# A change to a kernel

A Trainium2 kernel in raw Bass. Each change is traced through the code before it is run; then its result is given, and at the end why.

## The inputs

The reference program's inputs, by name, type and shape:

~~~text
x: float32 [128, 128, 2048]
cond_128: float32 [128, 128]
fside_S_0: float32 [128]
L0_cond_W0: float32 [128, 128]
L0_cond_b0: float32 [128]
L0_cond_W1: float32 [128, 128]
L0_cond_b1: float32 [128]
L0_cond_W2: float32 [128, 8]
L0_cond_b2: float32 [8]
L0_cond_weight: float32 [8, 128, 128, 1]
L0_cond_bias_k: float32 [8, 128]
L1_cond_weight: float32 [128, 32, 9]
L1_cond_c_weight: float32 [128, 128]
L2_cond_W0: float32 [128, 128]
L2_cond_b0: float32 [128]
L2_cond_W1: float32 [128, 128]
L2_cond_b1: float32 [128]
L2_cond_W2: float32 [128, 8]
L2_cond_b2: float32 [8]
L2_cond_weight: float32 [8, 128, 128, 1]
L2_cond_bias_k: float32 [8, 128]
L3_cond_weight: float32 [128, 32, 9]
L3_cond_c_weight: float32 [128, 128]
~~~

## The kernel

This version passes the check below. Parts that the changes do not touch are left out, as marked.

~~~python
import concourse.bass as bass
from concourse import mybir
from contextlib import ExitStack
def build_cond_resid(nc, x, small, mix_w, mix_b, conv_w, consts, scratch, out):
    fp32 = mybir.dt.float32
    f32r = mybir.dt.float32r
    ALU = mybir.AluOpType
    ACT = mybir.ActivationFunctionType
    AX_X = mybir.AxisListType.X
    B, C, T = x.shape
    PH = 4
    G = 4
    CG = C // G
    N = T // PH
    OFF = 3
    K = mix_b.shape[0]
    NL = 4
    HALO = N + 2
    SHIFTS = OFF * PH
    HIGH, LOW = 0, 1
    MIXES, CONVS = (0, 2), (1, 3)
    FIRST = 5 * 128 + 4 + 4 * K
    COLUMN, WIDTH = (0, 1, G + 1, G + 2), (1, G, 1, G)
    ctx = ExitStack()
    with ctx:
        def sb(name, shape, dt=fp32):
            return ctx.enter_context(nc.sbuf_tensor(name, shape, dt))
        def sem(name):
            return ctx.enter_context(nc.semaphore(name))
        x_t = sb("x_t", [128, G, N])
        xp = sb("xp", [128, 2, G, N], f32r)
        y1 = sb("y1", [128, 2, PH, HALO], f32r)
        y2 = sb("y2", [128, 2, G, N], f32r)
# ... lines 34 to 37 left out
        mix_sb = {l: sb(f"mix_sb{l}", [128, C, K + 1]) for l in MIXES}
        prod = {l: sb(f"prod{l}", [128, C, K + 1]) for l in MIXES}
        m_sum = {l: sb(f"m_sum{l}", [128, C]) for l in MIXES}
        m_own = {l: sb(f"m_own{l}", [128, 2, C], f32r) for l in MIXES}
        m_parts = {l: sb(f"m_parts{l}", [128, G, 2, C], f32r) for l in MIXES}
        bias = [sb(f"bias{l}", [128, WIDTH[l]]) for l in range(NL)]
        conv_raw = {l: sb(f"conv_raw{l}", [128, SHIFTS * 128]) for l in CONVS}
        conv_parts = {l: sb(f"conv_parts{l}", [128, 2, SHIFTS, 128], f32r) for l in CONVS}
        bias_table = sb("bias_table", [128, B, sum(WIDTH)])
        att_table = sb("att_table", [128, B, len(MIXES), K + 1])
        ps = ctx.enter_context(nc.psum_tensor("ps", [128, 8, N], fp32))
        consts_sb = sb("consts_sb", [128, 160])
        ident = consts_sb[:, 0:128]
        ident_g = consts_sb[:, 128:160]
        def flat(tile, pattern):
            return tile[:].rearrange(f"lane {pattern} -> lane ({pattern})")
        room = sb("room", [128, small.shape[1]])
# ... lines 55 to 65 left out
        emb_sb = part_of([128, B])
        mlp_w_sb = part_of([128, 4, 128])
        mlp_b_sb = part_of([128, 4])
        w2_sb = part_of([128, 2, K])
        b2_sb = part_of([128, 2, K])
        assert taken[0] == FIRST
        ctx_w_sb = part_of([128, 2, G, 128])
        side_sb = part_of([128, G])
        assert taken[0] == small.shape[1]
        mix_b_sb = sb("mix_b_sb", [K, 2, 128])
        hidden0 = sb("hidden0", [128, 2, B])
        hidden1 = sb("hidden1", [128, 2, B])
        att_sb = sb("att_sb", [128, 2, K])
        att_t = sb("att_t", [K, 2, B])
# ... lines 80 to 83 left out
        first_in, ctx_in, mix_b_in = sem("first_in"), sem("ctx_in"), sem("mix_b_in")
        mix_in = {l: sem(f"mix_in{l}") for l in MIXES}
        conv_in = {l: sem(f"conv_in{l}") for l in CONVS}
        hid0_mm, ctx_mm, hid1_mm = sem("hid0_mm"), sem("ctx_mm"), sem("hid1_mm")
        logit_mm, att_mm, att_t_mm, mix_b_mm = sem("logit_mm"), sem("att_mm"), sem("att_t_mm"), sem("mix_b_mm")
        hid0_set, hid1_set, expo_set = sem("hid0_set"), sem("hid1_set"), sem("expo_set")
        conv_high_set, mix_b_read = sem("conv_high_set"), sem("mix_b_read")
        table_act, table_dve = sem("table_act"), sem("table_dve")
        dve_chain = sem("dve_chain")
        logits_set, ctx_read, att_set = sem("logits_set"), sem("ctx_read"), sem("att_set")
        att_t_set = sem("att_t_set")
        conv_ident_set, conv_set = sem("conv_ident_set"), sem("conv_set")
        scaled = {l: sem(f"scaled{l}") for l in MIXES}
        summed = {l: sem(f"summed{l}") for l in MIXES}
        own_high = {l: sem(f"own_high{l}") for l in MIXES}
        own_set = {l: sem(f"own_set{l}") for l in MIXES}
        stored = {l: sem(f"stored{l}") for l in MIXES}
        spare_set, ones_set, zeros_set = sem("spare_set"), sem("ones_set"), sem("zeros_set")
        x_in = sem("x_in")
        m_in = {l: sem(f"m_in{l}") for l in (0, 2)}
        shuffled = [sem(f"shuffled{p}") for p in range(PH)]
        out_done = sem("out_done")
        mm = [sem(f"mm{l}") for l in range(NL)]
        x_high_set, x_low_set = sem("x_high_set"), sem("x_low_set")
# ... lines 108 to 113 left out
        def steps(step):
            for i in range(-1, 3):
                step(i, False)
        def last_steps(step):
            for i in range(B - 2, B + 2):
                step(i, False)
        def has(i, inner, lag):
            return inner or 0 <= i - lag < B
        def nth(j, k):
            return 4 * j + k + 1
        def is_last(i):
            return i - 2 == B - 1
        def by_phase(q):
            return ps[:, q, :].rearrange("c (m p) -> c p m", p=PH)
        def last_out(g, p):
            return flat(x_t, "g n")[CG * g:CG * (g + 1), :].rearrange("c (n p) -> c p n", p=PH)[:, p, :]
        def segment(part, q):
            return y1[:, part, :, 1 + q * (N // PH):1 + (q + 1) * (N // PH)]
        block = ctx.enter_context(nc.Block())
        @block.sync
        def _(sp):
            def load_x(j):
                for q in range(G):
                    sp.dma_start(x_t[CG * q:CG * (q + 1)],
                                 x[j].rearrange("(g c) (q n) -> q c g n", g=G, q=G)[q]).then_inc(x_in, 16)
            def store_matrix(layer, j):
                sp.wait_ge(own_set[layer], j + 1)
                sp.dma_start(scratch[layer // 2][bass.ds(j, 1)].rearrange("s c w o -> (s c) (w o)"),
                             flat(m_own[layer], "w o").bitcast(fp32)).then_inc(stored[layer], 16)
            def load_matrix(layer, j, first):
                if not first and layer == 0:
                    sp.wait_ge(mm[layer], 4 * j)
                sp.wait_ge(stored[layer], 16 * (j + 1))
                if not first and layer == 2:
                    sp.wait_ge(mm[layer], 4 * j)
                for q in range(G):
                    sp.dma_start(m_parts[layer][CG * q:CG * (q + 1)].rearrange("c g w o -> c g (w o)").bitcast(fp32),
                                 scratch[layer // 2][bass.ds(j, 1)].rearrange("s (g c) w o -> (s c) g (w o)", g=G)).then_inc(m_in[layer], 16)
            sp.dma_start(room[:, 0:FIRST], small[:, 0:FIRST]).then_inc(first_in, 16)
            sp.dma_start(consts_sb[:], consts).then_inc(first_in, 16)
            load_x(0)
            sp.dma_start(conv_raw[1][:], conv_w[0]).then_inc(conv_in[1], 16)
            sp.dma_start(mix_sb[0][:], mix_w[0]).then_inc(mix_in[0], 16)
            sp.dma_start(mix_b_sb[:], mix_b).then_inc(mix_b_in, 16)
            sp.dma_start(room[:, FIRST:], small[:, FIRST:]).then_inc(ctx_in, 16)
            sp.dma_start(mix_sb[2][:], mix_w[1]).then_inc(mix_in[2], 16)
            sp.dma_start(conv_raw[3][:], conv_w[1]).then_inc(conv_in[3], 16)
            store_matrix(0, 0)
            def step(i, inner):
                if has(i, inner, 1) and (inner or i > 1):
                    load_matrix(2, i - 1, False)
                if has(i, inner, -1):
                    load_matrix(0, i + 1, not inner and i == -1)
                if has(i, inner, 3):
                    sp.wait_ge(in_time_set, 4 * (i - 2))
                    sp.dma_start(out[i - 3], o_t[:]).then_inc(out_done, 16)
                if not inner and i == -1:
                    sp.wait_ge(x_low_set, 4)
                    load_x(1)
                if not inner and i == 0:
                    store_matrix(2, 0)
                    load_matrix(2, 0, True)
                if has(i, inner, -2):
                    store_matrix(0, i + 2)
                if has(i, inner, 2) and (inner or not is_last(i)):
                    for g in range(G // 2):
                        sp.wait_ge(phases_set, nth(i - 2, g))
                        for p in range(PH):
                            sp.dma_start(o_ch[CG * g:CG * (g + 1), p, :], o_ph[CG * p:CG * (p + 1), g, :]).then_inc(shuffled[p], 16)
                if has(i, inner, 0) and (inner or i != 0):
                    store_matrix(2, i)
                if has(i, inner, -2) and (inner or i != -1):
                    sp.wait_ge(x_low_set, 4 * (i + 2))
                    load_x(i + 2)
                if not inner and is_last(i):
                    for g in range(G):
                        sp.wait_ge(out_act, 2 * (g + 1))
                        sp.wait_ge(out_dve, 2 * (g + 1))
                        sp.dma_start(out[i - 2][CG * g:CG * (g + 1)],
                                     flat(x_t, "g n")[CG * g:CG * (g + 1)]).then_inc(out_done, 16)
            steps(step)
            with sp.Fori(3, B - 2) as i:
                step(i, True)
            last_steps(step)
            sp.wait_ge(out_done, 16 * (B - 1 + G))
        @block.tensor
        def _(pe):
            pe.wait_ge(first_in, 32)
            for l in range(2):
                nc.tensor.matmul(ps[:, l, 0:B], mlp_w_sb[:, 2 * l, :], emb_sb, start=True, stop=True).then_inc(hid0_mm, 1)
            for l in range(2):
                pe.wait_ge(hid0_set, l + 1)
                nc.tensor.matmul(ps[:, 2 + l, 0:B], mlp_w_sb[:, 2 * l + 1, :], hidden0[:, l, :], start=True, stop=True).then_inc(hid1_mm, 1)
            for l in range(2):
                pe.wait_ge(hid1_set, l + 1)
                nc.tensor.matmul(ps[:, 4 + l, 0:K], hidden1[:, l, :], w2_sb[:, l, :], start=True, stop=True).then_inc(logit_mm, 1)
            for l in range(2):
                pe.wait_ge(att_set, l + 1)
                for k in range(K):
                    last = nc.tensor.matmul(ps[:, 6 - 2 * l + k // 4, k % 4 * B:(k % 4 + 1) * B],
                                            att_sb[:, l, k:k + 1].broadcast_to([128, 128]), ident, start=True, stop=True)
                    if k % 4 == 3:
                        last.then_inc(att_mm, 1)
            for l in range(2):
                nc.tensor.matmul(ps[0:K, l, 0:B], att_sb[:, l, :], ident, start=True, stop=True).then_inc(att_t_mm, 1)
            def keep_busy(bank, times):
                for _ in range(times):
                    nc.tensor.matmul(ps[:, bank, :], xp[:, HIGH, 0, 0:128], xp[:, HIGH, 0, :], start=True, stop=True)
            pe.wait_ge(mix_b_in, 16)
            for l in range(2):
                pe.wait_ge(att_t_set, l + 1)
                nc.tensor.matmul(ps[:, 2 + l, 0:B], mix_b_sb[:, l, :], att_t[:, l, :], start=True, stop=True).then_inc(mix_b_mm, 1)
            pe.wait_ge(ctx_in, 16)
            pe.wait_ge(table_act, 1)
            pe.wait_ge(table_dve, 1)
            for l in range(2):
                for g in range(G):
                    last = nc.tensor.matmul(ps[:, 6 + l, g * B:(g + 1) * B], ctx_w_sb[:, l, g, :], emb_sb, start=True, stop=True)
                last.then_inc(ctx_mm, 1)
            pe.wait_ge(x_high_set, 1)
            keep_busy(0, 10)
            pe.wait_ge(mix_b_read, 2)
            PASSES = ((HIGH, HIGH), (HIGH, LOW), (LOW, HIGH))
            MIX, CONV = G * len(PASSES), SHIFTS * len(PASSES)
            ROUNDS = 2 * (MIX + CONV)
            LAG = 3
            def mix(layer, j, t, k, src, wait_src, wait_bank):
                rows = slice(CG * t, CG * (t + 1))
                g, n = divmod(k, len(PASSES))
                m, a = PASSES[n]
                if t == 0 and k == 0:
                    pe.wait_ge(m_in[layer], 16 * G * (j + 1))
                if t == 0 and n == 0:
                    pe.wait_ge(wait_src, nth(j, g))
                if k == 0:
                    wait_bank(t)
                ins = nc.tensor.matmul(ps[:, t, :], m_parts[layer][rows, g, m, :], src[rows, a, g, :],
                                       start=(k == 0), stop=(k == MIX - 1))
                if k == MIX - 1:
                    ins.then_inc(mm[layer], 1)
            def conv(layer, j, t, k, src, wait_src, wait_bank):
                rows = slice(CG * t, CG * (t + 1))
                s, n = divmod(k, len(PASSES))
                p_in, q = divmod(s, OFF)
                w, a = PASSES[n]
                if t == 0 and n == 0 and q == 0:
                    wait_src(p_in)
                if k == 0:
                    wait_bank(t)
                ins = nc.tensor.matmul(ps[:, 4 + t, :], conv_parts[layer][rows, w, PH * q + p_in, :], src[rows, a, p_in, q:q + N],
                                       start=(k == 0), stop=(k == CONV - 1))
                if k == CONV - 1:
                    ins.then_inc(mm[layer], 1)
            def tile_round(i, inner, t, r):
# ... lines 268 to 271 left out
                def free3(g):
                    if last:
                        pe.wait_ge(low_set[1], nth(i - 1, g))
                    elif before:
                        pe.wait_ge(phases_set, nth(i - 3, g))
                def free2(p):
                    if now:
                        pe.wait_ge(low_set[0], nth(i, p))
                    elif last:
                        pe.wait_ge(low_set[2], nth(i - 2, p))
                def free1(g):
                    if before:
                        pe.wait_ge(phases_set, nth(i - 2, g))
                    elif last:
                        pe.wait_ge(low_set[1], nth(i - 1, g))
                def ready3(p):
                    if p == 0 and not inner and i == 2:
                        pe.wait_ge(conv_set, 2)
                    pe.wait_ge(low_set[2], nth(i - 2, p))
                def ready1(p):
                    if p == 0:
                        if not inner and i == 0:
                            pe.wait_ge(zeros_set, 1)
                            pe.wait_ge(conv_set, 1)
                            pe.wait_ge(table_act, 2)
                            pe.wait_ge(table_dve, 2)
                            pe.wait_ge(ctx_read, 2)
                        pe.wait_ge(low_set[0], nth(i, G - 1))
                if r < MIX:
                    if now:
                        mix(0, i, t, r, xp, x_low_set, free0)
                elif r < MIX + CONV:
                    if before:
                        conv(3, i - 2, t, r - MIX, y3, ready3, free3)
# ... lines 306 to 310 left out
            def step(i, inner):
                if not inner and i == 0:
                    for r in range(MIX):
                        for t in range(G):
                            tile_round(0, False, t, r)
                for r in range(ROUNDS):
                    for t in range(G):
                        own = r - LAG * t
                        if not inner and i == 0 and own < MIX:
                            continue
                        if own >= 0:
                            tile_round(i, inner, t, own)
                        elif inner or i >= 0:
                            tile_round(i - 1, inner, t, own + ROUNDS)
# ... lines 325 to 329 left out
        def _(act):
# ... lines 331 to 333 left out
            for l in range(2):
                act.wait_ge(hid0_mm, l + 1)
                nc.scalar.activation(hidden0[:, l, :], ps[:, l, 0:B], ACT.Gelu, bias=mlp_b_sb[:, 2 * l:2 * l + 1]).then_inc(hid0_set, 1)
            for l in range(2):
                act.wait_ge(hid1_mm, l + 1)
                nc.scalar.activation(hidden1[:, l, :], ps[:, 2 + l, 0:B], ACT.Gelu,
                                     bias=mlp_b_sb[:, 2 * l + 1:2 * l + 2]).then_inc(hid1_set, 1)
            for l in range(2):
                act.wait_ge(logits_set, l + 1)
                nc.scalar.activation(expo[:, l, :], logits[:, l, :], ACT.Exp, bias=neg_max[:, l:l + 1],
                                     accum_out=total[:, l:l + 1]).then_inc(expo_set, 1)
            def conv_high_part(layer):
                act.wait_ge(conv_ident_set, layer // 2 + 1)
                nc.scalar.copy(flat(conv_parts[layer], "w s m")[:, 0:SHIFTS * 128], conv_raw[layer][:]).then_inc(conv_high_set, 1)
            def att_rows(l):
                act.wait_ge(att_mm, 2 * l + 1)
                nc.scalar.copy(att_table[:, :, l, 0:4].rearrange("c j k -> c k j"),
                               ps[:, 6 - 2 * l, :].rearrange("c (k j) -> c k j", k=4)).then_inc(table_act, 1)
            def x_high(j, first):
                act.wait_ge(x_in, 16 * G * (j + 1))
                if not first:
                    act.wait_ge(mm[0], 4 * j)
                for g in range(G):
                    nc.scalar.copy(xp[:, HIGH, g, :], x_t[:, g, :]).then_inc(x_high_set, 1)
            att_rows(0)
            x_high(0, True)
            conv_high_part(1)
            att_rows(1)
            for l in range(2):
                act.wait_ge(mix_b_mm, l + 1)
                nc.scalar.copy(bias_table[:, :, COLUMN[2 * l]], ps[:, 2 + l, 0:B]).then_inc(mix_b_read, 1)
            for l in range(2):
                act.wait_ge(ctx_mm, l + 1)
                for g in range(G):
                    last = nc.scalar.activation(bias_table[:, :, COLUMN[2 * l + 1] + g], ps[:, 6 + l, g * B:(g + 1) * B],
                                                ACT.Identity, bias=side_sb[:, g:g + 1])
                last.then_inc(ctx_read, 1)
            def high(layer, j, k, dst, src, first):
                act.wait_ge(mm[layer], nth(j, k))
                if k == 0:
                    act.wait_ge(bias_set[layer], j + 1)
                    if not first:
                        act.wait_ge(mm[layer + 1], 4 * j)
                nc.scalar.activation(dst, src, ACT.Identity,
                                     bias=bias[layer][:, k % WIDTH[layer]:k % WIDTH[layer] + 1]).then_inc(high_set[layer], 1)
            def step(i, inner):
                now, last, before = has(i, inner, 0), has(i, inner, 1), has(i, inner, 2)
                if last:
                    for g in range(G):
                        high(1, i - 1, g, y2[:, HIGH, g, :], ps[:, 4 + g, :], not inner and i == 1)
                if now:
                    for q in range(G):
                        high(0, i, q, segment(HIGH, q), by_phase(q), not inner and i == 0)
                if now and has(i, inner, -1):
                    x_high(i + 1, False)
                if before:
                    final = not inner and is_last(i)
                    for g in range(G):
                        act.wait_ge(mm[3], nth(i - 2, g))
                        if g == 0:
                            act.wait_ge(bias_set[3], i - 1)
                            if final:
                                act.wait_ge(x_low_set, 4 * B)
                            elif inner or i > 2:
                                for p in range(PH):
                                    act.wait_ge(shuffled[p], 16 * G * (i - 2))
                        if final:
                            for p in range(2):
                                rows = slice(CG * p, CG * (p + 1))
                                nc.scalar.activation(last_out(g, p), ps[rows, 4 + g, :], ACT.Identity,
                                                     bias=bias[3][rows, g:g + 1]).then_inc(out_act, 1)
                        else:
                            nc.scalar.activation(o_ph[:, g, :], ps[:, 4 + g, :], ACT.Identity,
                                                 bias=bias[3][:, g:g + 1]).then_inc(phases_set, 1)
                if not inner and i == 0:
                    conv_high_part(3)
                if last:
                    for p in range(PH):
                        high(2, i - 1, p, y3[:, HIGH, p, 1:N + 1], ps[:, p, :], not inner and i == 1)
                if before and (inner or not is_last(i)):
                    act.wait_ge(phases_set, 4 * (i - 1))
                    if inner or i > 2:
                        act.wait_ge(in_time_set, 4 * (i - 2))
                    for g in range(G // 2, G):
                        for p in range(PH):
                            act.dma_start(o_ch[CG * g:CG * (g + 1), p, :], o_ph[CG * p:CG * (p + 1), g, :]).then_inc(shuffled[p], 16)
            steps(step)
            with act.Fori(3, B - 2) as i:
# ... lines 422 to 424 left out
        def _(dve):
            chained = [0]
            def chain(ins):
                chained[0] += 1
                ins.then_inc(dve_chain, 1)
                dve.wait_ge(dve_chain, chained[0])
            def conv_identity(layer):
                dve.wait_ge(conv_in[layer], 16)
                shifts = conv_raw[layer][:].rearrange("p (s m) -> p s m", s=SHIFTS)
                for p in range(PH):
                    own = shifts[:, PH + p, CG * p:CG * (p + 1)]
                    last = nc.vector.tensor_tensor(own, own, ident_g, ALU.add)
                last.then_inc(conv_ident_set, 1)
            def conv_low_part(layer):
                dve.wait_ge(conv_high_set, layer // 2 + 1)
                parts = flat(conv_parts[layer], "w s m")
                nc.vector.tensor_tensor(parts[:, SHIFTS * 128:], conv_raw[layer][:], parts[:, 0:SHIFTS * 128].bitcast(fp32),
                                        ALU.subtract).then_inc(conv_set, 1)
            def att_rows(l):
                dve.wait_ge(att_mm, 2 * l + 2)
                nc.vector.tensor_copy(att_table[:, :, l, 4:K].rearrange("c j k -> c k j"),
                                      ps[:, 7 - 2 * l, :].rearrange("c (k j) -> c k j", k=4)).then_inc(table_dve, 1)
            def matrix(layer, j, first):
                l = layer // 2
                if first:
                    dve.wait_ge(mix_in[layer], 16)
                    dve.wait_ge(ones_set, 1)
                    dve.wait_ge(table_act, l + 1)
                    dve.wait_ge(table_dve, l + 1)
                if not first:
                    dve.wait_ge(summed[layer], j)
                nc.vector.tensor_tensor(prod[layer][:], mix_sb[layer][:],
                                        att_table[:, bass.ds(j, 1), l, :].broadcast_to([128, C, K + 1]),
                                        ALU.mult).then_inc(scaled[layer], 1)
                dve.wait_ge(scaled[layer], j + 1)
                nc.vector.tensor_reduce(m_sum[layer][:], prod[layer][:], AX_X, ALU.add).then_inc(summed[layer], 1)
                dve.wait_ge(summed[layer], j + 1)
                if not first:
                    dve.wait_ge(stored[layer], 16 * j)
                nc.vector.tensor_copy(m_own[layer][:, HIGH], m_sum[layer][:]).then_inc(own_high[layer], 1)
                dve.wait_ge(own_high[layer], j + 1)
                nc.vector.tensor_tensor(m_own[layer][:, LOW], m_sum[layer][:], m_own[layer][:, HIGH].bitcast(fp32),
                                        ALU.subtract).then_inc(own_set[layer], 1)
            dve.wait_ge(first_in, 32)
            for l in range(2):
                dve.wait_ge(logit_mm, l + 1)
                chain(nc.vector.tensor_tensor(logits[:, l, :], ps[:, 4 + l, 0:K], b2_sb[:, l, :], ALU.add))
                chain(nc.vector.reduce_max(top[:, l:l + 1], logits[:, l, :], AX_X))
                nc.vector.tensor_scalar(neg_max[:, l:l + 1], top[:, l:l + 1], -1.0, None, ALU.mult).then_inc(logits_set, 1)
            for l in range(2):
                dve.wait_ge(expo_set, l + 1)
                chain(nc.vector.reciprocal(inv[:, l:l + 1], total[:, l:l + 1]))
                nc.vector.tensor_scalar(att_sb[:, l, :], expo[:, l, :], inv[:, l:l + 1], None, ALU.mult).then_inc(att_set, 1)
            att_rows(0)
            matrix(0, 0, True)
            for l in range(2):
                dve.wait_ge(att_t_mm, l + 1)
                nc.vector.tensor_copy(att_t[:, l, :], ps[0:K, l, 0:B]).then_inc(att_t_set, 1)
            conv_identity(1)
            att_rows(1)
            matrix(0, 1, False)
            conv_low_part(1)
            def low(layer, j, k, dst, src, high):
                dve.wait_ge(high_set[layer], nth(j, k))
                nc.vector.scalar_tensor_tensor(out=dst, in0=src, scalar=bias[layer][:, k % WIDTH[layer]:k % WIDTH[layer] + 1],
                                               in1=high.bitcast(fp32), op0=ALU.add, op1=ALU.subtract).then_inc(low_set[layer], 1)
            def step(i, inner):
                now, last = has(i, inner, 0), has(i, inner, 1)
                if last:
                    for g in range(G):
                        low(1, i - 1, g, y2[:, LOW, g, :], ps[:, 4 + g, :], y2[:, HIGH, g, :])
                if now:
                    for q in range(G):
                        low(0, i, q, segment(LOW, q), by_phase(q), segment(HIGH, q))
                if not inner and i == 0:
                    matrix(2, 0, True)
                if now and has(i, inner, -2):
                    matrix(0, i + 2, False)
                if now and (inner or i != 0):
                    matrix(2, i, False)
                if not inner and is_last(i):
                    dve.wait_ge(bias_set[3], B)
                    dve.wait_ge(x_low_set, 4 * B)
                    for g in range(G):
                        dve.wait_ge(mm[3], nth(i - 2, g))
                        for p in range(2, PH):
                            rows = slice(CG * p, CG * (p + 1))
                            nc.vector.tensor_scalar(last_out(g, p), ps[rows, 4 + g, :], bias[3][rows, g:g + 1], None,
                                                    ALU.add).then_inc(out_dve, 1)
                if last:
                    for p in range(PH):
                        low(2, i - 1, p, y3[:, LOW, p, 1:N + 1], ps[:, p, :], y3[:, HIGH, p, 1:N + 1])
# ... lines 517 to 520 left out
        @block.gpsimd
        def _(pool):
            nc.gpsimd.memset(spare[:], 0.0).then_inc(spare_set, 1)
            nc.gpsimd.memset(att_table[:, :, :, K:K + 1], 1.0).then_inc(ones_set, 1)
            for beside in (y1, y3):
                last = nc.gpsimd.memset(beside[:, :, :, 0:HALO:HALO - 1].bitcast(fp32), 0.0)
            last.then_inc(zeros_set, 1)
            def conv_identity(layer):
                pool.wait_ge(conv_in[layer], 16)
                shifts = conv_raw[layer][:].rearrange("p (s m) -> p s m", s=SHIFTS)
                for p in range(PH):
                    own = shifts[:, PH + p, CG * p:CG * (p + 1)]
                    last = nc.gpsimd.tensor_tensor(own, own, ident_g, ALU.add)
                last.then_inc(conv_ident_set, 1)
            def conv_low_part(layer):
                pool.wait_ge(conv_high_set, layer // 2 + 1)
                parts = flat(conv_parts[layer], "w s m")
                nc.gpsimd.tensor_tensor(parts[:, SHIFTS * 128:], conv_raw[layer][:], parts[:, 0:SHIFTS * 128].bitcast(fp32),
                                        ALU.subtract).then_inc(conv_set, 1)
            def set_bias(layer, j):
                nc.gpsimd.tensor_copy(bias[layer][:], bias_table[:, bass.ds(j, 1), COLUMN[layer]:COLUMN[layer] + WIDTH[layer]].rearrange("c j g -> c (j g)")).then_inc(bias_set[layer], 1)
            def x_low(j):
                for g in range(G):
                    pool.wait_ge(x_high_set, nth(j, g))
                    nc.gpsimd.tensor_tensor(xp[:, LOW, g, :], x_t[:, g, :], xp[:, HIGH, g, :].bitcast(fp32),
                                            ALU.subtract).then_inc(x_low_set, 1)
            def in_time(j):
                ov = o_t[:].rearrange("c (n p) -> c p n", p=PH)
                for p in range(PH):
                    nc.gpsimd.tensor_copy(ov[:, p, :], o_ch[:, p, :]).then_inc(in_time_set, 1)
            def step(i, inner):
                now, last, before = has(i, inner, 0), has(i, inner, 1), has(i, inner, 2)
                if now and last:
                    pool.wait_ge(low_set[1], 4 * i)
                    set_bias(1, i)
                if now and (inner or i + 1 < B):
                    pool.wait_ge(low_set[0], 4 * (i + 1))
                    set_bias(0, i + 1)
                if now and has(i, inner, -1):
                    x_low(i + 1)
                if not inner and i == 0:
                    conv_low_part(3)
                if before and (inner or i - 1 < B):
                    pool.wait_ge(phases_set, 4 * (i - 1))
                    set_bias(3, i - 1)
                if before and (inner or not is_last(i)):
                    if inner or i > 2:
                        pool.wait_ge(out_done, 16 * (i - 2))
                    for p in range(PH):
                        pool.wait_ge(shuffled[p], 16 * G * (i - 1))
                if last and (inner or i < B):
                    pool.wait_ge(low_set[2], 4 * i)
                    set_bias(2, i)
                if before and (inner or not is_last(i)):
                    in_time(i - 2)
            pool.wait_ge(first_in, 32)
            x_low(0)
            pool.wait_ge(mix_b_read, 2)
            pool.wait_ge(ctx_read, 2)
            for layer in range(NL):
                set_bias(layer, 0)
            conv_identity(3)
            steps(step)
            with pool.Fori(3, B - 2) as i:
                step(i, True)
            last_steps(step)
def kernel(x, cond_128, fside_S_0, **weights):
# ... lines 588 to 593 left out
    B, C, T = x.shape
    K = w["L0_cond_bias_k"].shape[0]
    G, PH, SHIFTS = 4, 4, 12
    CG = C // G
    TAPS = w["L1_cond_weight"].shape[2]
# ... lines 599 to 633 left out
    aps = {name: nc.dram_tensor(name, a.shape, mybir.dt.from_np(a.dtype), kind="ExternalInput").ap()
           for name, a in arrays.items()}
    scratch = nc.dram_tensor("mixed", (2, B, C, 2, C), mybir.dt.float32, kind="Internal").ap()
    out = nc.dram_tensor("out", (B, C, T), mybir.dt.float32, kind="ExternalOutput").ap()
# ... lines 638 to 641 left out
~~~

## The check

Each version is built for the chip and then run in the instruction-level simulator with its race detector on. The run must end, and the outputs must be finite and agree with the reference within bounds. A version can fail by a data race, a semaphore race, a deadlock, NaN or inf, wrong values, a read of memory that it has not written, or a refusal by the build. The simulator fills memory that was never written with NaN and refuses most reads of bytes that still belong to an earlier tile.

## Change 1, to the kernel above

~~~diff
--- before.py
+++ after.py
@@ -45,6 +45,8 @@
         conv_parts = {l: sb(f"conv_parts{l}", [128, 2, SHIFTS, 128], f32r) for l in CONVS}
         bias_table = sb("bias_table", [128, B, sum(WIDTH)])
         att_table = sb("att_table", [128, B, len(MIXES), K + 1])
+        att_first = sb("att_first", [128, len(MIXES), K + 1])
+        spread = sb("spread", [128, 128], f32r)
         ps = ctx.enter_context(nc.psum_tensor("ps", [128, 8, N], fp32))
         consts_sb = sb("consts_sb", [128, 160])
         ident = consts_sb[:, 0:128]
@@ -98,6 +100,10 @@
         own_high = {l: sem(f"own_high{l}") for l in MIXES}
         own_set = {l: sem(f"own_set{l}") for l in MIXES}
         stored = {l: sem(f"stored{l}") for l in MIXES}
+        att_first_mm, att_first_set = sem("att_first_mm"), sem("att_first_set")
+        spread_set, spread_mm = sem("spread_set"), sem("spread_mm")
+        spread_act, spread_dve = sem("spread_act"), sem("spread_dve")
+        filler_set = sem("filler_set")
         spare_set, ones_set, zeros_set = sem("spare_set"), sem("ones_set"), sem("zeros_set")
         x_in = sem("x_in")
         m_in = {l: sem(f"m_in{l}") for l in (0, 2)}
@@ -141,29 +147,32 @@
                 sp.dma_start(scratch[layer // 2][bass.ds(j, 1)].rearrange("s c w o -> (s c) (w o)"),
                              flat(m_own[layer], "w o").bitcast(fp32)).then_inc(stored[layer], 16)
             def load_matrix(layer, j, first):
-                if not first and layer == 0:
+                if layer == 0:
                     sp.wait_ge(mm[layer], 4 * j)
-                sp.wait_ge(stored[layer], 16 * (j + 1))
-                if not first and layer == 2:
-                    sp.wait_ge(mm[layer], 4 * j)
+                    sp.wait_ge(stored[layer], 16 * j)
+                else:
+                    sp.wait_ge(stored[layer], 16 * (j + 1))
+                    if not first:
+                        sp.wait_ge(mm[layer], 4 * j)
                 for q in range(G):
                     sp.dma_start(m_parts[layer][CG * q:CG * (q + 1)].rearrange("c g w o -> c g (w o)").bitcast(fp32),
                                  scratch[layer // 2][bass.ds(j, 1)].rearrange("s (g c) w o -> (s c) g (w o)", g=G)).then_inc(m_in[layer], 16)
             sp.dma_start(room[:, 0:FIRST], small[:, 0:FIRST]).then_inc(first_in, 16)
             sp.dma_start(consts_sb[:], consts).then_inc(first_in, 16)
+            sp.dma_start(mix_b_sb[:], mix_b).then_inc(mix_b_in, 16)
+            sp.dma_start(mix_sb[0][:], mix_w[0]).then_inc(mix_in[0], 16)
             load_x(0)
             sp.dma_start(conv_raw[1][:], conv_w[0]).then_inc(conv_in[1], 16)
-            sp.dma_start(mix_sb[0][:], mix_w[0]).then_inc(mix_in[0], 16)
-            sp.dma_start(mix_b_sb[:], mix_b).then_inc(mix_b_in, 16)
             sp.dma_start(room[:, FIRST:], small[:, FIRST:]).then_inc(ctx_in, 16)
             sp.dma_start(mix_sb[2][:], mix_w[1]).then_inc(mix_in[2], 16)
             sp.dma_start(conv_raw[3][:], conv_w[1]).then_inc(conv_in[3], 16)
-            store_matrix(0, 0)
             def step(i, inner):
                 if has(i, inner, 1) and (inner or i > 1):
                     load_matrix(2, i - 1, False)
-                if has(i, inner, -1):
-                    load_matrix(0, i + 1, not inner and i == -1)
+                if not inner and i in (0, 1):
+                    store_matrix(0, i + 1)
+                if has(i, inner, 0) and has(i, inner, -1):
+                    load_matrix(0, i + 1, False)
                 if has(i, inner, 3):
                     sp.wait_ge(in_time_set, 4 * (i - 2))
                     sp.dma_start(out[i - 3], o_t[:]).then_inc(out_done, 16)
@@ -173,7 +182,7 @@
                 if not inner and i == 0:
                     store_matrix(2, 0)
                     load_matrix(2, 0, True)
-                if has(i, inner, -2):
+                if has(i, inner, -2) and (inner or i > 0):
                     store_matrix(0, i + 2)
                 if has(i, inner, 2) and (inner or not is_last(i)):
                     for g in range(G // 2):
@@ -198,51 +207,72 @@
             sp.wait_ge(out_done, 16 * (B - 1 + G))
         @block.tensor
         def _(pe):
-            pe.wait_ge(first_in, 32)
-            for l in range(2):
-                nc.tensor.matmul(ps[:, l, 0:B], mlp_w_sb[:, 2 * l, :], emb_sb, start=True, stop=True).then_inc(hid0_mm, 1)
-            for l in range(2):
-                pe.wait_ge(hid0_set, l + 1)
-                nc.tensor.matmul(ps[:, 2 + l, 0:B], mlp_w_sb[:, 2 * l + 1, :], hidden0[:, l, :], start=True, stop=True).then_inc(hid1_mm, 1)
-            for l in range(2):
-                pe.wait_ge(hid1_set, l + 1)
-                nc.tensor.matmul(ps[:, 4 + l, 0:K], hidden1[:, l, :], w2_sb[:, l, :], start=True, stop=True).then_inc(logit_mm, 1)
-            for l in range(2):
-                pe.wait_ge(att_set, l + 1)
+            def keep_busy(times):
+                for _ in range(times):
+                    nc.tensor.matmul(ps[:, 7, :], y2[:, HIGH, 0, 0:128], y2[:, HIGH, 0, :], start=True, stop=True)
+            def att_to_all(l):
                 for k in range(K):
                     last = nc.tensor.matmul(ps[:, 6 - 2 * l + k // 4, k % 4 * B:(k % 4 + 1) * B],
                                             att_sb[:, l, k:k + 1].broadcast_to([128, 128]), ident, start=True, stop=True)
                     if k % 4 == 3:
                         last.then_inc(att_mm, 1)
+            pe.wait_ge(filler_set, 1)
+            keep_busy(7)
+            pe.wait_ge(first_in, 32)
+            for l in range(2):
+                nc.tensor.matmul(ps[:, l, 0:B], mlp_w_sb[:, 2 * l, :], emb_sb, start=True, stop=True).then_inc(hid0_mm, 1)
+            keep_busy(1)
+            for l in range(2):
+                pe.wait_ge(hid0_set, l + 1)
+                nc.tensor.matmul(ps[:, 2 + l, 0:B], mlp_w_sb[:, 2 * l + 1, :], hidden0[:, l, :], start=True, stop=True).then_inc(hid1_mm, 1)
+            keep_busy(1)
+            for l in range(2):
+                pe.wait_ge(hid1_set, l + 1)
+                nc.tensor.matmul(ps[:, 4 + l, 0:K], hidden1[:, l, :], w2_sb[:, l, :], start=True, stop=True).then_inc(logit_mm, 1)
+            keep_busy(3)
+            for l in range(2):
+                pe.wait_ge(att_set, l + 1)
+                nc.tensor.matmul(ps[:, 2 + l, 0:K], ident[:, 0:1].broadcast_to([128, 128]), att_sb[:, l, :],
+                                 start=True, stop=True).then_inc(att_first_mm, 1)
             for l in range(2):
                 nc.tensor.matmul(ps[0:K, l, 0:B], att_sb[:, l, :], ident, start=True, stop=True).then_inc(att_t_mm, 1)
-            def keep_busy(bank, times):
-                for _ in range(times):
-                    nc.tensor.matmul(ps[:, bank, :], xp[:, HIGH, 0, 0:128], xp[:, HIGH, 0, :], start=True, stop=True)
+            att_to_all(0)
             pe.wait_ge(mix_b_in, 16)
             for l in range(2):
                 pe.wait_ge(att_t_set, l + 1)
-                nc.tensor.matmul(ps[:, 2 + l, 0:B], mix_b_sb[:, l, :], att_t[:, l, :], start=True, stop=True).then_inc(mix_b_mm, 1)
-            pe.wait_ge(ctx_in, 16)
-            pe.wait_ge(table_act, 1)
-            pe.wait_ge(table_dve, 1)
-            for l in range(2):
-                for g in range(G):
-                    last = nc.tensor.matmul(ps[:, 6 + l, g * B:(g + 1) * B], ctx_w_sb[:, l, g, :], emb_sb, start=True, stop=True)
-                last.then_inc(ctx_mm, 1)
-            pe.wait_ge(x_high_set, 1)
-            keep_busy(0, 10)
+                nc.tensor.matmul(ps[:, 2 + l, B:2 * B], mix_b_sb[:, l, :], att_t[:, l, :], start=True, stop=True).then_inc(mix_b_mm, 1)
+            att_to_all(1)
+            pe.wait_ge(spread_set, 1)
+            pe.wait_ge(own_set[0], 1)
+            for g in range(G):
+                rows = slice(CG * g, CG * (g + 1))
+                nc.tensor.matmul(ps[:, g, N // 2:], spread[rows, :], flat(m_own[0], "w o")[rows, :],
+                                 start=True, stop=True).then_inc(spread_mm, 1)
+            def side_bias():
+                pe.wait_ge(ctx_in, 16)
+                pe.wait_ge(table_act, 1)
+                pe.wait_ge(table_dve, 1)
+                for l in range(2):
+                    for g in range(G):
+                        last = nc.tensor.matmul(ps[:, 6 + l, g * B:(g + 1) * B], ctx_w_sb[:, l, g, :], emb_sb, start=True, stop=True)
+                    last.then_inc(ctx_mm, 1)
             pe.wait_ge(mix_b_read, 2)
             PASSES = ((HIGH, HIGH), (HIGH, LOW), (LOW, HIGH))
             MIX, CONV = G * len(PASSES), SHIFTS * len(PASSES)
             ROUNDS = 2 * (MIX + CONV)
             LAG = 3
-            def mix(layer, j, t, k, src, wait_src, wait_bank):
+            def mix(layer, j, t, k, src, wait_src, wait_bank, first=False):
                 rows = slice(CG * t, CG * (t + 1))
                 g, n = divmod(k, len(PASSES))
                 m, a = PASSES[n]
                 if t == 0 and k == 0:
-                    pe.wait_ge(m_in[layer], 16 * G * (j + 1))
+                    if layer == 2:
+                        pe.wait_ge(m_in[layer], 16 * G * (j + 1))
+                    elif first:
+                        pe.wait_ge(spread_act, 1)
+                        pe.wait_ge(spread_dve, 1)
+                    else:
+                        pe.wait_ge(m_in[layer], 16 * G * j)
                 if t == 0 and n == 0:
                     pe.wait_ge(wait_src, nth(j, g))
                 if k == 0:
@@ -284,6 +314,10 @@
                         pe.wait_ge(phases_set, nth(i - 2, g))
                     elif last:
                         pe.wait_ge(low_set[1], nth(i - 1, g))
+                    elif g < 2:
+                        pe.wait_ge(table_act, 2 + g)
+                    else:
+                        pe.wait_ge(ctx_read, g - 1)
                 def ready3(p):
                     if p == 0 and not inner and i == 2:
                         pe.wait_ge(conv_set, 2)
@@ -293,13 +327,10 @@
                         if not inner and i == 0:
                             pe.wait_ge(zeros_set, 1)
                             pe.wait_ge(conv_set, 1)
-                            pe.wait_ge(table_act, 2)
-                            pe.wait_ge(table_dve, 2)
-                            pe.wait_ge(ctx_read, 2)
                         pe.wait_ge(low_set[0], nth(i, G - 1))
                 if r < MIX:
                     if now:
-                        mix(0, i, t, r, xp, x_low_set, free0)
+                        mix(0, i, t, r, xp, x_low_set, free0, not inner and i == 0)
                 elif r < MIX + CONV:
                     if before:
                         conv(3, i - 2, t, r - MIX, y3, ready3, free3)
@@ -313,6 +344,7 @@
                     for r in range(MIX):
                         for t in range(G):
                             tile_round(0, False, t, r)
+                    side_bias()
                 for r in range(ROUNDS):
                     for t in range(G):
                         own = r - LAG * t
@@ -345,29 +377,35 @@
             def conv_high_part(layer):
                 act.wait_ge(conv_ident_set, layer // 2 + 1)
                 nc.scalar.copy(flat(conv_parts[layer], "w s m")[:, 0:SHIFTS * 128], conv_raw[layer][:]).then_inc(conv_high_set, 1)
-            def att_rows(l):
-                act.wait_ge(att_mm, 2 * l + 1)
-                nc.scalar.copy(att_table[:, :, l, 0:4].rearrange("c j k -> c k j"),
-                               ps[:, 6 - 2 * l, :].rearrange("c (k j) -> c k j", k=4)).then_inc(table_act, 1)
+            def att_rows(bank, l, half):
+                act.wait_ge(att_mm, 2 * l + half + 1)
+                nc.scalar.copy(att_table[:, :, l, 4 * half:4 * half + 4].rearrange("c j k -> c k j"),
+                               ps[:, bank, :].rearrange("c (k j) -> c k j", k=4)).then_inc(table_act, 1)
             def x_high(j, first):
                 act.wait_ge(x_in, 16 * G * (j + 1))
                 if not first:
                     act.wait_ge(mm[0], 4 * j)
                 for g in range(G):
                     nc.scalar.copy(xp[:, HIGH, g, :], x_t[:, g, :]).then_inc(x_high_set, 1)
-            att_rows(0)
+            def side_bias():
+                for l in range(2):
+                    act.wait_ge(ctx_mm, l + 1)
+                    for g in range(G):
+                        last = nc.scalar.activation(bias_table[:, :, COLUMN[2 * l + 1] + g], ps[:, 6 + l, g * B:(g + 1) * B],
+                                                    ACT.Identity, bias=side_sb[:, g:g + 1])
+                    last.then_inc(ctx_read, 1)
+            for l in range(2):
+                act.wait_ge(att_t_mm, l + 1)
+                nc.scalar.copy(att_t[:, l, :], ps[0:K, l, 0:B]).then_inc(att_t_set, 1)
+            att_rows(6, 0, 0)
+            for l in range(2):
+                act.wait_ge(mix_b_mm, l + 1)
+                nc.scalar.copy(bias_table[:, :, COLUMN[2 * l]], ps[:, 2 + l, B:2 * B]).then_inc(mix_b_read, 1)
             x_high(0, True)
+            act.wait_ge(spread_mm, 2)
+            nc.scalar.copy(m_parts[0][:, 0:2].rearrange("c g w o -> c g (w o)"), ps[:, 0:2, N // 2:]).then_inc(spread_act, 1)
             conv_high_part(1)
-            att_rows(1)
-            for l in range(2):
-                act.wait_ge(mix_b_mm, l + 1)
-                nc.scalar.copy(bias_table[:, :, COLUMN[2 * l]], ps[:, 2 + l, 0:B]).then_inc(mix_b_read, 1)
-            for l in range(2):
-                act.wait_ge(ctx_mm, l + 1)
-                for g in range(G):
-                    last = nc.scalar.activation(bias_table[:, :, COLUMN[2 * l + 1] + g], ps[:, 6 + l, g * B:(g + 1) * B],
-                                                ACT.Identity, bias=side_sb[:, g:g + 1])
-                last.then_inc(ctx_read, 1)
+            att_rows(4, 1, 0)
             def high(layer, j, k, dst, src, first):
                 act.wait_ge(mm[layer], nth(j, k))
                 if k == 0:
@@ -384,6 +422,9 @@
                 if now:
                     for q in range(G):
                         high(0, i, q, segment(HIGH, q), by_phase(q), not inner and i == 0)
+                if not inner and i == 0:
+                    att_rows(5, 1, 1)
+                    side_bias()
                 if now and has(i, inner, -1):
                     x_high(i + 1, False)
                 if before:
@@ -428,44 +469,47 @@
                 chained[0] += 1
                 ins.then_inc(dve_chain, 1)
                 dve.wait_ge(dve_chain, chained[0])
-            def conv_identity(layer):
-                dve.wait_ge(conv_in[layer], 16)
-                shifts = conv_raw[layer][:].rearrange("p (s m) -> p s m", s=SHIFTS)
-                for p in range(PH):
-                    own = shifts[:, PH + p, CG * p:CG * (p + 1)]
-                    last = nc.vector.tensor_tensor(own, own, ident_g, ALU.add)
-                last.then_inc(conv_ident_set, 1)
             def conv_low_part(layer):
                 dve.wait_ge(conv_high_set, layer // 2 + 1)
                 parts = flat(conv_parts[layer], "w s m")
                 nc.vector.tensor_tensor(parts[:, SHIFTS * 128:], conv_raw[layer][:], parts[:, 0:SHIFTS * 128].bitcast(fp32),
                                         ALU.subtract).then_inc(conv_set, 1)
-            def att_rows(l):
-                dve.wait_ge(att_mm, 2 * l + 2)
-                nc.vector.tensor_copy(att_table[:, :, l, 4:K].rearrange("c j k -> c k j"),
-                                      ps[:, 7 - 2 * l, :].rearrange("c (k j) -> c k j", k=4)).then_inc(table_dve, 1)
-            def matrix(layer, j, first):
+            def att_rows(bank, l, half):
+                dve.wait_ge(att_mm, 2 * l + half + 1)
+                nc.vector.tensor_copy(att_table[:, :, l, 4 * half:4 * half + 4].rearrange("c j k -> c k j"),
+                                      ps[:, bank, :].rearrange("c (k j) -> c k j", k=4)).then_inc(table_dve, 1)
+            def att_of_first(l):
+                dve.wait_ge(att_first_mm, l + 1)
+                nc.vector.tensor_copy(att_first[:, l, 0:K], ps[:, 2 + l, 0:K]).then_inc(att_first_set, 1)
+            def matrix(layer, j, first=False, second=False):
                 l = layer // 2
                 if first:
                     dve.wait_ge(mix_in[layer], 16)
                     dve.wait_ge(ones_set, 1)
-                    dve.wait_ge(table_act, l + 1)
-                    dve.wait_ge(table_dve, l + 1)
-                if not first:
+                    dve.wait_ge(att_first_set, l + 1)
+                    att = att_first[:, l:l + 1, :]
+                else:
                     dve.wait_ge(summed[layer], j)
-                nc.vector.tensor_tensor(prod[layer][:], mix_sb[layer][:],
-                                        att_table[:, bass.ds(j, 1), l, :].broadcast_to([128, C, K + 1]),
+                    att = att_table[:, bass.ds(j, 1), l, :]
+                nc.vector.tensor_tensor(prod[layer][:], mix_sb[layer][:], att.broadcast_to([128, C, K + 1]),
                                         ALU.mult).then_inc(scaled[layer], 1)
                 dve.wait_ge(scaled[layer], j + 1)
                 nc.vector.tensor_reduce(m_sum[layer][:], prod[layer][:], AX_X, ALU.add).then_inc(summed[layer], 1)
                 dve.wait_ge(summed[layer], j + 1)
-                if not first:
+                if layer == 0 and second:
+                    dve.wait_ge(spread_mm, G)
+                elif layer == 0 and not first:
+                    dve.wait_ge(stored[layer], 16 * (j - 1))
+                elif not first:
                     dve.wait_ge(stored[layer], 16 * j)
                 nc.vector.tensor_copy(m_own[layer][:, HIGH], m_sum[layer][:]).then_inc(own_high[layer], 1)
                 dve.wait_ge(own_high[layer], j + 1)
                 nc.vector.tensor_tensor(m_own[layer][:, LOW], m_sum[layer][:], m_own[layer][:, HIGH].bitcast(fp32),
                                         ALU.subtract).then_inc(own_set[layer], 1)
+            nc.vector.memset(y2[:, HIGH, 0, :].bitcast(fp32), 0.0).then_inc(filler_set, 1)
             dve.wait_ge(first_in, 32)
+            nc.vector.tensor_copy(spread[:].rearrange("c (t o) -> c t o", t=G),
+                                  ident_g.rearrange("c (t o) -> c t o", t=1).broadcast_to([128, G, CG])).then_inc(spread_set, 1)
             for l in range(2):
                 dve.wait_ge(logit_mm, l + 1)
                 chain(nc.vector.tensor_tensor(logits[:, l, :], ps[:, 4 + l, 0:K], b2_sb[:, l, :], ALU.add))
@@ -475,14 +519,17 @@
                 dve.wait_ge(expo_set, l + 1)
                 chain(nc.vector.reciprocal(inv[:, l:l + 1], total[:, l:l + 1]))
                 nc.vector.tensor_scalar(att_sb[:, l, :], expo[:, l, :], inv[:, l:l + 1], None, ALU.mult).then_inc(att_set, 1)
-            att_rows(0)
-            matrix(0, 0, True)
-            for l in range(2):
-                dve.wait_ge(att_t_mm, l + 1)
-                nc.vector.tensor_copy(att_t[:, l, :], ps[0:K, l, 0:B]).then_inc(att_t_set, 1)
-            conv_identity(1)
-            att_rows(1)
-            matrix(0, 1, False)
+            for l in range(2):
+                att_of_first(l)
+            matrix(0, 0, first=True)
+            for g in range(G):
+                if g == 1:
+                    dve.wait_ge(spread_mm, G)
+                    nc.vector.tensor_copy(m_parts[0][:, 2:4].rearrange("c g w o -> c g (w o)"), ps[:, 2:4, N // 2:]).then_inc(spread_dve, 1)
+                dve.wait_ge(x_high_set, g + 1)
+                nc.vector.tensor_tensor(xp[:, LOW, g, :], x_t[:, g, :], xp[:, HIGH, g, :].bitcast(fp32),
+                                        ALU.subtract).then_inc(x_low_set, 1)
+            att_rows(7, 0, 1)
             conv_low_part(1)
             def low(layer, j, k, dst, src, high):
                 dve.wait_ge(high_set[layer], nth(j, k))
@@ -497,11 +544,17 @@
                     for q in range(G):
                         low(0, i, q, segment(LOW, q), by_phase(q), segment(HIGH, q))
                 if not inner and i == 0:
-                    matrix(2, 0, True)
-                if now and has(i, inner, -2):
-                    matrix(0, i + 2, False)
+                    dve.wait_ge(table_act, 1)
+                    dve.wait_ge(table_dve, 1)
+                    matrix(0, 1, second=True)
+                    matrix(2, 0, first=True)
+                if not inner and i == 1:
+                    matrix(0, 2)
+                    dve.wait_ge(table_act, 3)
+                if now and has(i, inner, -2) and (inner or i != 0):
+                    matrix(0, i + 2)
                 if now and (inner or i != 0):
-                    matrix(2, i, False)
+                    matrix(2, i)
                 if not inner and is_last(i):
                     dve.wait_ge(bias_set[3], B)
                     dve.wait_ge(x_low_set, 4 * B)
@@ -521,6 +574,7 @@
         @block.gpsimd
         def _(pool):
             nc.gpsimd.memset(spare[:], 0.0).then_inc(spare_set, 1)
+            nc.gpsimd.memset(att_first[:, :, K:K + 1], 1.0)
             nc.gpsimd.memset(att_table[:, :, :, K:K + 1], 1.0).then_inc(ones_set, 1)
             for beside in (y1, y3):
                 last = nc.gpsimd.memset(beside[:, :, :, 0:HALO:HALO - 1].bitcast(fp32), 0.0)
@@ -574,12 +628,14 @@
                 if before and (inner or not is_last(i)):
                     in_time(i - 2)
             pool.wait_ge(first_in, 32)
-            x_low(0)
+            conv_identity(1)
             pool.wait_ge(mix_b_read, 2)
-            pool.wait_ge(ctx_read, 2)
-            for layer in range(NL):
+            for layer in MIXES:
                 set_bias(layer, 0)
             conv_identity(3)
+            pool.wait_ge(ctx_read, 2)
+            for layer in CONVS:
+                set_bias(layer, 0)
             steps(step)
             with pool.Fori(3, B - 2) as i:
                 step(i, True)
~~~

### Trace

**Step 1. The diff, hunk by hunk.**
- Tiles `att_first` [128,2,K+1] and `spread` [128,128] f32r are added, under 600 bytes a partition.
- Seven semaphores are added: `att_first_mm`, `att_first_set`, `spread_set`, `spread_mm`, `spread_act`, `spread_dve`, `filler_set`.
- SP: layer 0's matrix for j=0 no longer passes through `scratch`. Thresholds on `stored[0]` fall by 16, and stores 1 and 2 move to steps 0 and 1.
- PE: filler matmuls go to bank 7, `att_first` to banks 2 and 3 columns 0:K, `mix_b` to banks 2 and 3 columns B:2B, and `spread` to banks 0 to 3 columns 256:512. The side bias moves after the first mixes.
- PE: `mix` gets a `first` path, `free1` gets a case for i=0, and `ready1` loses its table and ctx waits.
- ACT: takes the `att_t` copies, three `att_rows`, the copy of half of `m_parts[0]`, and a late side bias.
- DVE: takes the filler memset, `spread`, `att_of_first`, the other half of `m_parts[0]`, and `x_low` for j=0. `matrix` gets new cases.
- Pool: clears to 1.0 one more column, does `conv_identity(1)`, and sets biases in two groups.

From the printed shapes, N=512 (one bank), 4B=N gives B=128, CG=32 and K=8.

**Step 2. Layer 0 counts.** Is the shift by one matrix consistent? Store 1 is the first store, so `stored[0]`=16 after it. `load_matrix(0,1)` waits `mm[0]`≥4 and `stored`≥16, and fills `m_in[0]` to 64; the mix of j=1 waits `16 * G * j`=64. `matrix(0,2)` waits `stored`≥16 before overwriting `m_own`, which is store 1. For a middle j=50 the wait is 784, exactly stores 1 to 49. SP stores 1 at i=0, 2 and 3 at i=1, 4 at i=2, then i+2, so the last (127) falls at i=125. `matrix(0,1)` reuses `m_own` after `spread_mm`≥4. The counts agree.

**Step 3. The spread values.** `spread[c, 32t+o]` equals `ident_g[c,o]`. With rows 32g to 32g+31, output row 32t+o is `m_own[32g+o]`, 256 columns. That is the layout `load_matrix` wrote: every row group q holds `scratch` rows 32g+c. Each matmul targets one bank, and each row tile has its own bank. Copies `[:, 0:2]` (ACT) and `[:, 2:4]` (DVE) cover all four groups; the first mix waits for both.

**Step 4. First attention row.** `ident[:, 0:1].broadcast_to([128, 128])` selects sample 0 onto all partitions. Column K is written by Pool before the `att_table` memset, whose `ones_set` DVE awaits. The Trainium skill's GPSIMD page has each core finish its share of one instruction before starting the next, so that later completion covers the earlier memset. Columns 0:K are covered by `dve.wait_ge(att_first_set, l + 1)`.

**Step 5. Table reads.** `table_act` counts 1 for bank 6, 2 for bank 4, 3 for bank 5; `table_dve` counts 1 for bank 7. `matrix(0,1)` waits both at 1, which completes l=0. `matrix(2,1)` follows `dve.wait_ge(table_act, 3)`. At i=0 `free1` sends bank 4 to count 2, bank 5 to 3, and banks 6 and 7 to `ctx_read` 1 and 2. All four match.

**Step 6. Could the reordered start hang?** DVE's x-low loop needs `x_high_set`. ACT reaches `x_high` after `att_t`, bank 6 and `mix_b`, none of which needs DVE's loop. PE's spread needs `own_set[0]`≥1 only. PE's first mixes then need `spread_act`, `spread_dve` and `x_low_set`; both engines get there. `conv_high_part(1)` needs Pool's `conv_identity(1)`, now ahead of Pool's other waits. Pool's `ctx_read` wait needs ACT's step 0, whose `high(0,…)` needs `bias_set[0]`, already set with the MIXES. SP at i=0 waits `own_set[0]`≥2, which DVE reaches after `low(0,0,…)`. No cycle appears.

**Step 7. `x_low_set` has two incrementers.** Can Pool's increments meet a wait meant for DVE's four? Pool's `x_low(1)` waits `x_high_set`≥5, ACT waits for `load_x(1)`, and SP issues that after `x_low_set`≥4. The engines are ordered.

**Step 8. Filler.** `keep_busy` reads `y2` after `filler_set` and writes bank 7, which nobody reads before `att_to_all(0)` rewrites it. ACT's later `y2` write waits `mm[1]`, behind PE's reads. Harmless.

**Step 9. Banks 2 and 3: PE against DVE.** PE writes `ps[:, 2 + l, 0:K]` and increments `att_first_mm`. DVE then runs `nc.vector.tensor_copy(att_first[:, l, 0:K], ps[:, 2 + l, 0:K])` and increments `att_first_set`. PE's next write to that bank is `ps[:, 2 + l, B:2 * B]`, behind `mix_b_in` and `pe.wait_ge(att_t_set, l + 1)`. Does either imply DVE's read is over? `att_t_set` now comes from ACT, which waited only `att_t_mm`; `mix_b_in` comes from a DMA. `att_first_set` is awaited only by DVE itself. So the mix-bias write and DVE's read share a bank and all four quadrants with no ordering. The bytes differ (0:8 against 128:256), but the Trainium skill's PSUM page says two engines in one bank and quadrant collide even at disjoint columns.

**Step 10. The same banks: ACT.** ACT reads `ps[:, 2 + l, B:2 * B]` after `mix_b_mm`; nothing orders this with DVE's read in step 9 either. PE then issues `ps[:, g, N // 2:]` for g=2,3 after `spread_set` and `own_set[0]`≥1, both from DVE. `pe.wait_ge(mix_b_read, 2)` stands after those matmuls. So the spread write into banks 2 and 3 is unordered with ACT's read as well. DVE's spread read is safe: it follows `x_high_set`≥1, behind ACT's mix-bias read.

**Step 11. Remaining bank users.** Banks 0 and 1 are ordered by `att_t_set` before the spread. Step 9's DVE read does precede the spread, through `own_set[0]`. Side bias in banks 6 and 7 follows `table_act` and `table_dve`. `free0` is partly left out, but the first mix waits listed in step 3 already cover banks 0 to 3.

**Step 12. Forecast.** Counts, values and progress hold. Among the open places are disjoint-column sharings of banks 2 and 3: the mix-bias write against DVE's `att_first` read, and the spread write against ACT's mix-bias read. Likely timing separates them, but no semaphore does, so a detector that orders by bank should report a PSUM conflict. If it compares only bytes, the version passes.

Verdict before the run: it fails with a data race (chance of passing: 40 in 100).

### Result

The version failed with a data race.

~~~text
PsumBankConflict: PSUM bank conflict (core 0): PE WRITE(ps) and the earlier DVE READ(ps) both use PSUM bank 2, partitions 0-31, and nothing orders them: the earlier instruction is DVE instruction #13 and engine PE is only synchronized with DVE instructions through #12.
Prior Instruction I-3384 : DVE TensorCopy wait:S[att_first_mm]>=1 out=[dt.float32@att_first_set:[[18, 128], [1, 8]]] in=[dt.float32@ps_set+1024:[[4096, 128], [1, 8]]]  update:S[att_first_set]++1
Current Instruction I-366 :  PE Matmult wait:S[att_t_set]>=1 out=[dt.float32@ps_set+1152:[[4096, 128], [1, 128]]] in=[dt.float32@att_t_set:[[256, 8], [1, 128]], dt.float32@mix_b_sb_set:[[256, 8], [1, 128]]] start_tensor_calc=True stop_tensor_calc=True tile_size=(32, 128) tile_position=(0, 0)  update:S[mix_b_mm]++1
Prior Instruction Traceback:
  File 
~~~

## Trying a fix

Steps 9 and 10 found it. PE I-366, waiting `att_t_set`>=1, writes bank 2 while DVE I-3384, instruction #13, reads it; PE knows DVE only through #12. The traceback is cut. PE needs `att_first_set` there and `mix_b_read` before `spread`, on both banks.

~~~diff
--- before.py
+++ after.py
@@ -241,8 +241,10 @@
             for l in range(2):
                 pe.wait_ge(att_t_set, l + 1)
+                pe.wait_ge(att_first_set, l + 1)
                 nc.tensor.matmul(ps[:, 2 + l, B:2 * B], mix_b_sb[:, l, :], att_t[:, l, :], start=True, stop=True).then_inc(mix_b_mm, 1)
             att_to_all(1)
             pe.wait_ge(spread_set, 1)
             pe.wait_ge(own_set[0], 1)
+            pe.wait_ge(mix_b_read, 2)
             for g in range(G):
                 rows = slice(CG * g, CG * (g + 1))
@@ -257,5 +259,4 @@
                         last = nc.tensor.matmul(ps[:, 6 + l, g * B:(g + 1) * B], ctx_w_sb[:, l, g, :], emb_sb, start=True, stop=True)
                     last.then_inc(ctx_mm, 1)
-            pe.wait_ge(mix_b_read, 2)
             PASSES = ((HIGH, HIGH), (HIGH, LOW), (LOW, HIGH))
             MIX, CONV = G * len(PASSES), SHIFTS * len(PASSES)
~~~

`att_first_set` follows each DVE read, so the mix-bias write and, through `mix_b_mm`, ACT's read come after it. `mix_b_read` at 2 now precedes all `spread` writes. DVE reaches 2 from `att_first_mm` alone, and ACT reads the mix bias before waiting for `spread_mm`, so no cycle forms. No count or space changes. The remaining risk is a second fault behind the first, perhaps in `free0`, whose lines are left out. Chance of passing: 85 in 100.

The patched version passed the check.

The run confirms that the patched version builds and passes with both waits in place; it was not run on a chip. The `att_first_set` wait cures the reported pair. The moved `mix_b_read` wait answers step 10's pair, which no message named and no run tested alone. Placed before the loop, it also holds back the `spread` writes to banks 0 and 1, so their possible overlap with ACT's mix-bias reads is given up. The change is otherwise kept.

## Why change 1 failed

The deciding rule is on the Trainium skill's PSUM page: two engines in one bank and quadrant must be ordered, whichever columns they touch. Before the change, banks 2 and 3 held no `att_first` row, and `mix_b_read` was awaited before PE next wrote them. By that page a chip is harmed too if the accesses overlap: `PSUM_COLLISION` and wrong data read. This is not run.

The trace in hindsight. The forecast was right, and by the real cause: step 9 names the pair, the banks and the missing wait. Two clauses of step 6 are false. It puts `conv_identity(1)` "now ahead of Pool's other waits", but `pool.wait_ge(first_in, 32)` precedes it. It also says that PE's spread needs `own_set[0]`≥1 "only", but `pe.wait_ge(spread_set, 1)` stands there too; DVE sets `spread_set` before `own_set[0]`. The finding of no cycle is not affected, and the patched version ran to its end.

The message settles step 12's doubt: for two engines in PSUM the checker orders by bank and quadrant, not by bytes. In the patched version step 10's unordered ACT and DVE reads are ordered too, through `att_first_set` and `mix_b_mm`. Step 11 calls `free0` partly left out, but no line of its definition is printed; it carried no weight.

To carry over. When a copy out of PSUM moves to another engine, or a bank gains a second tenant in other columns, list every access to that bank, reads included. For each later access by another engine to the same bank and quadrant, find the wait, direct or through other engines, that puts it after the earlier one's completion.
